# A change to a kernel

A Trainium2 kernel in Tile for eight cores. Each change is traced through the code before it is run; then its result is given, and at the end why.

## The inputs

From the reference program:

~~~python
kernel_name = 'mk_flamingo_gated_d1_seqx_r4_d4dccf'
~~~

The reference program's inputs, by name, type and shape, before any split over the cores:

~~~text
x: bfloat16 [4, 512, 512]
ctx_2048: bfloat16 [4, 1601, 512]
g_xattn: bfloat16 [1]
g_ffn: bfloat16 [1]
L0_ffn_w_gate: bfloat16 [512, 2048]
L0_ffn_w_up: bfloat16 [512, 2048]
L0_ffn_w_down: bfloat16 [2048, 512]
~~~

## The kernel

This version passes the check below.

~~~python
from contextlib import ExitStack
import numpy as np
import ml_dtypes
from concourse import bass, mybir
BF = mybir.dt.bfloat16
F32 = mybir.dt.float32
I32 = mybir.dt.int32
U16 = mybir.dt.uint16
ALU = mybir.AluOpType
ACT = mybir.ActivationFunctionType
ENG = mybir.EngineType
PSUM = bass.MemoryType.PSUM
SCALE = 1.0 / float(np.sqrt(32.0))
NKC = 13
MAGIC = 0x5F3759DF
def input_shard_spec():
    return {
        "x": (("core_a", "core_b"), None, None),
        "ctx_2048": (("core_a", "core_b"), None, None),
    }
def mask_table():
    p = np.arange(128)[:, None]
    pos = np.arange(128)
    loc = (3 - pos // 32) * 32 + pos % 32
    tabs = []
    for par in range(2):
        vis = lambda t: (p <= 2 * t[None, :] + par + 1).astype(np.float32)
        m = [np.tile(vis((loc + 32)[96:]), (1, 4)), np.tile(vis((loc - 32)[:96]), (1, 4)), np.tile(vis((loc - 96)[:32]), (1, 4))]
        tabs.append(np.concatenate(m, 1))
    return np.stack(tabs).astype(ml_dtypes.bfloat16)
def kernel(tc, ins, outs):
    nc = tc.nc
    x, ctx = ins["x"], ins["ctx_2048"]
    wg, wu, wd = ins["L0_ffn_w_gate"], ins["L0_ffn_w_up"], ins["L0_ffn_w_down"]
    out = outs[0]
    pid = nc.partition_id()
    par = nc.snap(pid % 2)
    table = nc.inline_tensor(mask_table(), name="masks")
    eye = nc.inline_tensor(np.eye(128, dtype=np.float32).astype(ml_dtypes.bfloat16), name="eye")
    with ExitStack() as es:
        one = es.enter_context(tc.tile_pool(name="one", bufs=1))
        ppool = es.enter_context(tc.tile_pool(name="pp", bufs=2))
        work = es.enter_context(tc.tile_pool(name="work", bufs=2))
        ps2 = es.enter_context(tc.tile_pool(name="ps2", bufs=2, space=PSUM))
        ps1 = es.enter_context(tc.tile_pool(name="ps1", bufs=1, space=PSUM))
        es.enter_context(tc.manual_schedule(engines={ENG.PE, ENG.Activation, ENG.SP}))
        xin = one.tile([128, 2, 2, 512], BF, name="xin")
        xv = x.rearrange("o (b a r two) d -> a r (o b) two d", b=2, a=4, two=2)
        C = one.tile([128, NKC, 512], BF, name="C")
        cv = ctx.rearrange("o s d -> (o s) d")
        ident = one.tile([128, 128], BF, name="ident")
        def load_x(eng, b, a):
            eng.dma_start(out=xin[32 * a:32 * a + 32, b], in_=xv[3 - a][:, b])
        def load_c(eng, a, b):
            eng.dma_start(out=C[:, a:b, :], in_=cv[a * 128:b * 128, :].rearrange("(k p) d -> p k d", p=128))
        load_x(nc.sync, 0, 0)
        load_x(nc.scalar, 0, 1)
        load_x(nc.sync, 0, 2)
        load_x(nc.scalar, 0, 3)
        load_c(nc.sync, 0, 2)
        nc.scalar.dma_start(out=ident[:], in_=eye[:])
        load_c(nc.sync, 2, 4)
        load_c(nc.scalar, 4, 6)
        cst = one.tile([128, 640], BF, name="cst")
        warm = one.tile([128, 2], F32, name="warm")
        nc.vector.memset(warm[:], 0.0)
        warm2 = one.tile([128, 2], F32, name="warm2")
        nc.scalar.activation(warm2[:], warm[:], ACT.Tanh)
        load_c(nc.sync, 6, 8)
        load_c(nc.sync, 8, 10)
        load_c(nc.sync, 10, 12)
        nc.gpsimd.memset(C[64:128, 12, :], 0.0)
        nc.sync.dma_start(out=C[:65, 12, :], in_=cv[1536:1601, :])
        for a in range(4):
            load_x(nc.sync, 1, a)
        nc.gpsimd.dma_start(out=cst[:], in_=table[:][bass.ds(par, 1)].rearrange("o p f -> (o p) f"))
        gx = one.tile([128, 2], BF, name="gx")
        nc.gpsimd.dma_start(out=gx[:, 0:1], in_=ins["g_xattn"][:].partition_broadcast(128))
        nc.gpsimd.dma_start(out=gx[:, 1:2], in_=ins["g_ffn"][:].partition_broadcast(128))
        Wg = one.tile([128, 4, 2048], BF, name="Wg")
        Wu = one.tile([128, 4, 2048], BF, name="Wu")
        Wd = one.tile([128, 4, 4, 512], BF, name="Wd")
        wgv = wg.rearrange("(k p) i -> p k i", p=128)
        wuv = wu.rearrange("(k p) i -> p k i", p=128)
        wdv = wd.rearrange("(s p c) d -> p s c d", p=128, c=4)
        for s in range(2):
            nc.sync.dma_start(out=Wg[:, 2 * s:2 * s + 2, :], in_=wgv[:, 2 * s:2 * s + 2, :])
            nc.sync.dma_start(out=Wu[:, 2 * s:2 * s + 2, :], in_=wuv[:, 2 * s:2 * s + 2, :])
        for s in range(2):
            nc.sync.dma_start(out=Wd[:, 2 * s:2 * s + 2], in_=wdv[:, 2 * s:2 * s + 2])
        V1 = one.tile([128, NKC, 16, 33], BF, name="V1")
        KT = one.tile([128, 4, NKC * 128], BF, name="KT")
        QT = one.tile([128, 4, 2, 4, 128], BF, name="QT")
        nc.vector.memset(QT[:, :, 0], 0.0)
        nc.gpsimd.memset(QT[:, :, 1], 0.0)
        nc.gpsimd.memset(V1[:, 0:12, :, 32:33], 1.0)
        nc.gpsimd.memset(V1[:, 12, :, 32:33], 0.0)
        nc.gpsimd.memset(V1[0:65, 12, :, 32:33], 1.0)
        P12 = [one.tile([128, 4, 128], BF, name=f"P12_{i}") for i in range(2)]
        for t in P12:
            nc.gpsimd.memset(t[:], 0.0)
        mh = one.tile([128, 1], F32, name="mh")
        nc.gpsimd.memset(mh[:], -0.5)
        tg = one.tile([128, 2], F32, name="tg")
        def v1_copy(k0, k1):
            nc.gpsimd.tensor_copy(V1[:, k0:k1, :, 0:32], C[:, k0:k1, :].rearrange("p k (h d) -> p k h d", d=32))
        def rsqrt_newton(v, name):
            ve = work.tile([128, 1], F32, name=name + "e")
            nc.vector.tensor_scalar(out=ve[:], in0=v, scalar1=1e-5, scalar2=None, op0=ALU.add)
            h = work.tile([128, 1], I32, name=name + "h")
            nc.vector.tensor_scalar(out=h[:], in0=ve[:].bitcast(I32), scalar1=1, scalar2=None, op0=ALU.logical_shift_right)
            y = work.tile([128, 1], F32, name=name + "y")
            nc.vector.tensor_scalar(out=y[:].bitcast(I32), in0=h[:], scalar1=-1.0, scalar2=float(MAGIC), op0=ALU.mult, op1=ALU.add)
            c = 1.0
            for i in range(3):
                u = work.tile([128, 1], F32, name=f"{name}u{i}")
                nc.vector.scalar_tensor_tensor(out=u[:], in0=y[:], scalar=ve[:, 0:1], in1=y[:], op0=ALU.mult, op1=ALU.mult)
                z = work.tile([128, 1], F32, name=f"{name}z{i}")
                nc.vector.scalar_tensor_tensor(out=z[:], in0=u[:], scalar=3.0 * c * c, in1=y[:], op0=ALU.subtract, op1=ALU.mult)
                y = z
                c = -2.0 * c ** 3
            r = work.tile([128, 1], F32, name=name + "r")
            nc.vector.tensor_scalar(out=r[:], in0=y[:], scalar1=1.0 / c, scalar2=None, op0=ALU.mult)
            return r
        def rsqrt_pow(v, name):
            ve = work.tile([128, 1], F32, name=name + "e")
            nc.vector.tensor_scalar(out=ve[:], in0=v, scalar1=1e-5, scalar2=None, op0=ALU.add)
            r = work.tile([128, 1], F32, name=name + "r")
            nc.gpsimd.tensor_tensor(out=r[:], in0=ve[:], in1=mh[:], op=ALU.pow)
            return r
        def ln1(b):
            st = work.tile([128, 6], F32, name="st")
            mv = work.tile([128, 2], F32, name="mv")
            nc.vector.bn_stats(st[:], xin[:, b, bass.ds(par, 1), :].rearrange("p o d -> p (o d)"))
            nc.vector.bn_aggr(mv[:], st[:])
            r = rsqrt_newton(mv[:, 1:2], f"ln1{b}")
            xn = work.tile([128, 512], BF, name="xn")
            nc.vector.tensor_scalar(out=xn[:], in0=xin[:, b, bass.ds(par, 1), :].rearrange("p o d -> p (o d)"), scalar1=mv[:, 0:1], scalar2=r[:, 0:1],
                                    op0=ALU.subtract, op1=ALU.mult)
            return xn
        def q_transposes(xn):
            tp = ps2.tile([128, 4, 128], BF, name="tp", tag="AV")
            for k in range(4):
                nc.tensor.transpose(tp[:, k, :], xn[:, k * 128:(k + 1) * 128], ident[:])
            return tp
        def k_transposes(i):
            n = min(2, NKC - 2 * i)
            T = ps1.tile([128, 2, 4, 128], BF, name="T", tag="GU"[i % 2])
            for kk in range(n):
                for hc in range(4):
                    nc.tensor.transpose(T[:, kk, hc, :], C[:, 2 * i + kk, hc * 128:(hc + 1) * 128], ident[:])
            return T
        def k_evac(i, T, lo, hi, eng):
            n = min(2, NKC - 2 * i)
            src = T[:, 0:n, lo:hi].rearrange("p k c f -> p c k f")
            dst = KT[:, lo:hi, 2 * i * 128:(2 * i + n) * 128].rearrange("p c (k f) -> p c k f", k=n)
            if eng is nc.scalar:
                nc.scalar.copy(dst, src)
            else:
                eng.tensor_copy(dst, src)
        x1 = [one.tile([128, 512], F32, name=f"x1_{b}") for b in range(2)]
        st2 = [one.tile([128, 4, 6], F32, name=f"st2_{b}") for b in range(2)]
        rc = one.tile([128, 2, 16, 1], F32, name="rc")
        steps = [(b, hc, g) for b in range(2) for hc in range(4) for g in range((10 + 2 * b) // 2)]
        Ptile, AVtile = {}, {}
        def step_scores(t):
            b, hc, g = steps[t]
            last = 8 + 2 * b
            if g == 0:
                Ptile[b, hc] = ppool.tile([128, 12, 512], BF, name="P")
            P = Ptile[b, hc]
            S = ps2.tile([128, 2, 512], F32, name="S", tag="S")
            for h in range(2):
                k = 2 * g + h
                if k <= last:
                    nc.tensor.matmul(S[:, h, :], KT[:, hc, k * 128:(k + 1) * 128], QT[:, hc, b].rearrange("p j q -> p (j q)"),
                                     start=True, stop=True)
                else:
                    nc.tensor.matmul(S[:, h, 0:384], KT[:, hc, k * 128:(k + 1) * 128], QT[:, hc, b, :, 0:96],
                                     start=True, stop=True, skip_group_check=True)
                    nc.tensor.matmul(S[:, h, 384:512], KT[:, hc, (k + 1) * 128:(k + 2) * 128], QT[:, hc, b, :, 0:32],
                                     start=True, stop=True, skip_group_check=True)
            nc.scalar.activation(P[:, 2 * g:2 * g + 2, :], S[:], ACT.Exp, scale=SCALE)
            if 2 * g == last:
                pa = P[:, last].rearrange("p (h q) -> p h q", h=4)[:, :, 96:128]
                nc.vector.tensor_tensor(out=pa, in0=pa, in1=cst[:, 0:128].rearrange("p (h q) -> p h q", h=4), op=ALU.mult)
                pb = P[:, last + 1, 0:384]
                nc.vector.tensor_tensor(out=pb, in0=pb, in1=cst[:, 128:512], op=ALU.mult)
                z = P12[hc % 2]
                nc.vector.tensor_tensor(out=z[:, :, 0:32], in0=P[:, last + 1, 384:512].rearrange("p (h q) -> p h q", h=4),
                                        in1=cst[:, 512:640].rearrange("p (h q) -> p h q", h=4), op=ALU.mult)
        def step_values(t):
            b, hc, g = steps[t]
            last = 8 + 2 * b
            if g == 0:
                AVtile[b, hc] = ps2.tile([128, 4, 33], F32, name="AV")
            AV, P, z = AVtile[b, hc], Ptile[b, hc], P12[hc % 2]
            for k in (2 * g, 2 * g + 1) if 2 * g < last else (last, last + 1, last + 2):
                for hh in range(4):
                    n = 128
                    if k <= last:
                        lhs = P[:, k, hh * 128:(hh + 1) * 128]
                    elif k == last + 1:
                        lhs, n = P[:, k, hh * 96:(hh + 1) * 96], 96
                    else:
                        lhs = z[:, hh, :]
                    nc.tensor.matmul(AV[0:n, hh, :], lhs, V1[:, k, hc * 4 + hh, :], start=(k == 0 and hh == 0),
                                     stop=(k == last + 2), skip_group_check=True)
            if 2 * g == last:
                r = rc[:, b, hc * 4:hc * 4 + 4]
                nc.vector.reciprocal(r, AV[:, :, 32:33])
                o1 = work.tile([128, 4, 32], F32, name="o1")
                nc.vector.tensor_tensor(out=o1[:], in0=AV[:, :, 0:32], in1=r.to_broadcast([128, 4, 32]), op=ALU.mult)
                sl = slice(hc * 128, (hc + 1) * 128)
                nc.vector.scalar_tensor_tensor(out=x1[b][:, sl], in0=o1[:].rearrange("p h d -> p (h d)"), scalar=tg[:, 0:1],
                                               in1=xin[:, b, bass.ds(par, 1), sl].rearrange("p o d -> p (o d)"), op0=ALU.mult, op1=ALU.add)
                nc.vector.bn_stats(st2[b][:, hc, :], x1[b][:, sl])
        hT, hs = {}, {}
        def ffn_in(b):
            m2 = work.tile([128, 2], F32, name="m2")
            nc.vector.bn_aggr(m2[:], st2[b][:])
            r2 = rsqrt_pow(m2[:, 1:2], "ln2")
            h2 = work.tile([128, 512], BF, name="h2")
            nc.vector.tensor_scalar(out=h2[:], in0=x1[b][:], scalar1=m2[:, 0:1], scalar2=r2[:, 0:1],
                                    op0=ALU.subtract, op1=ALU.mult)
            return h2
        def ffn_transpose(b, h2):
            tp = ps1.tile([128, 4, 128], BF, name="tp2", tag="G")
            for k in range(4):
                nc.tensor.transpose(tp[:, k, :], h2[:, k * 128:(k + 1) * 128], ident[:])
            hT[b] = work.tile([128, 4, 128], BF, name="hT")
            nc.vector.tensor_copy(hT[b][:], tp[:])
            hs[b] = work.tile([128, 4, 4, 128], BF, name="hs")
        def gate_up(b, s, wide):
            if wide:
                GU = ps2.tile([128, 2, 4, 128], F32, name="GU", tag="S")
                G, U = GU[:, 0], GU[:, 1]
            else:
                G = ps1.tile([128, 4, 128], F32, name="G", tag="G")[:]
                U = ps1.tile([128, 4, 128], F32, name="U", tag="U")[:]
            for ps, W in ((G, Wg), (U, Wu)):
                for c in range(4):
                    for k in range(4):
                        nc.tensor.matmul(ps[:, c, :], W[:, k, 512 * s + c:512 * s + 512:4], hT[b][:, k, :],
                                         start=(k == 0), stop=(k == 3), skip_group_check=True)
                    yield
            h = work.tile([128, 4, 128], BF, name="h")
            a = work.tile([128, 4, 128], BF, name="a")
            if b == 0:
                th = work.tile([128, 4, 128], BF, name="th")
                nc.scalar.activation(th[:], G, ACT.Tanh, scale=0.5)
                a1 = work.tile([128, 4, 128], F32, name="a1")
                nc.vector.scalar_tensor_tensor(out=a1[:], in0=th[:], scalar=1.0, in1=G, op0=ALU.add, op1=ALU.mult)
                nc.vector.tensor_tensor(out=h[:], in0=a1[:], in1=U, op=ALU.mult)
                nc.vector.tensor_scalar(out=a[:].bitcast(U16), in0=h[:].bitcast(U16), scalar1=0x7FFF, scalar2=None, op0=ALU.bitwise_and)
            else:
                a1 = work.tile([128, 4, 128], F32, name="a1")
                nc.scalar.activation(a1[:], G, ACT.Silu)
                nc.vector.tensor_tensor(out=h[:], in0=a1[:], in1=U, op=ALU.mult)
                nc.scalar.activation(a[:], h[:], ACT.Abs)
            M = work.tile([128, 2, 128], BF, name="M")
            m = work.tile([128, 2, 128], BF, name="m")
            nc.vector.tensor_tensor(out=M[:], in0=a[:, 0:2, :], in1=a[:, 2:4, :], op=ALU.max)
            nc.vector.tensor_tensor(out=m[:], in0=a[:, 0:2, :], in1=a[:, 2:4, :], op=ALU.min)
            t1 = work.tile([128, 2, 128], BF, name="t1")
            nc.vector.tensor_tensor(out=t1[:, 0, :], in0=M[:, 0, :], in1=M[:, 1, :], op=ALU.min)
            nc.vector.tensor_tensor(out=t1[:, 1, :], in0=m[:, 0, :], in1=m[:, 1, :], op=ALU.max)
            th2 = work.tile([128, 1, 128], BF, name="th2")
            nc.vector.tensor_tensor(out=th2[:, 0, :], in0=t1[:, 0, :], in1=t1[:, 1, :], op=ALU.max)
            ge = work.tile([128, 4, 128], BF, name="ge")
            nc.vector.tensor_tensor(out=ge[:], in0=a[:], in1=th2[:].to_broadcast([128, 4, 128]), op=ALU.is_ge)
            nc.vector.tensor_tensor(out=hs[b][:, s], in0=ge[:], in1=h[:], op=ALU.mult)
            yield
        def down(b, Y, s, lo, hi):
            for c in range(4):
                nc.tensor.matmul(Y[:, lo:hi], hs[b][:, s, c, :], Wd[:, s, c, lo:hi], start=(s == 0 and c == 0), stop=(s == 3 and c == 3))
        def send(res, n, name):
            every = one.tile([128, 8, n], BF, name="every" + name)
            with tc.collective(replica_groups=[list(range(8))], shared_outs=[every[:]], sems=1) as cc:
                inc = cc.remote_dma_broadcast_einops(every[:], res, remote_sem=cc.sems[0], repeat="R p f -> S p R f")
                cc.wait_inc(cc.sems[0], inc, acquire=[every[:]])
            return every
        def store(b, every, lo, hi):
            ov = out.rearrange("b (g a r two) d -> g a r b two d", g=2, a=4, two=2)
            for a in range(4):
                src = every[32 * a:32 * a + 32, :, 0:hi - lo].rearrange("p (b t) d -> p b t d", t=2)
                if hi - lo == 512:
                    nc.sync.dma_start(out=ov[b, 3 - a].rearrange("r b t d -> r b (t d)"), in_=src.rearrange("p b t d -> p b (t d)"))
                else:
                    for t, eng in enumerate((nc.sync, nc.scalar)):
                        eng.dma_start(out=ov[b, 3 - a][:, :, t, lo:hi], in_=src[:, :, t, :])
        xn0 = ln1(0)
        T = k_transposes(0)
        k_evac(0, T, 0, 1, nc.scalar)
        tp = q_transposes(xn0)
        for j in range(4):
            r = slice(32 * j, 32 * j + 32)
            if j % 2:
                nc.scalar.copy(QT[r, 0, 0, j, :], tp[r, 0])
            else:
                nc.vector.tensor_copy(QT[r, 0, 0, j, :], tp[r, 0])
        T1 = k_transposes(1)
        step_scores(0)
        k_evac(1, T1, 0, 4, nc.vector)
        k_evac(0, T, 1, 4, nc.vector)
        for j in range(4):
            r = slice(32 * j, 32 * j + 32)
            nc.vector.tensor_copy(QT[r, 1:4, 0, j, :], tp[r, 1:4])
        T2 = k_transposes(2)
        step_scores(1)
        k_evac(2, T2, 0, 4, nc.vector)
        for i in range(3):
            v1_copy(2 * i, 2 * i + 2)
        nc.scalar.activation(tg[:], gx[:], ACT.Tanh)
        nc.vector.tensor_scalar(out=tg[:, 1:2], in0=tg[:, 1:2], scalar1=0.5, scalar2=None, op0=ALU.mult)
        n = len(steps)
        late = None
        filler = iter(())
        h2 = {}
        every = {}
        for t in range(n):
            if t + 3 <= 6:
                Tn = k_transposes(t + 3)
                k_evac(t + 3, Tn, 0, 4, nc.vector)
                v1_copy(2 * t + 6, min(2 * t + 8, NKC))
            if t + 2 < n:
                step_scores(t + 2)
            if late is not None:
                step_values(late)
                late = None
            b, hc, g = steps[t]
            if 2 * g == 8 + 2 * b:
                late = t
            else:
                step_values(t)
            if t == 5:
                xn1 = ln1(1)
                warmp = work.tile([128, 1], F32, name="warmp")
                nc.gpsimd.tensor_tensor(out=warmp[:], in0=mh[:], in1=mh[:], op=ALU.mult)
                nc.gpsimd.tensor_tensor(out=warmp[:], in0=warmp[:], in1=mh[:], op=ALU.pow)
            if t == 7:
                tp = q_transposes(xn1)
                for j in range(4):
                    r = slice(32 * j, 32 * j + 32)
                    nc.vector.tensor_copy(QT[r, :, 1, j, :], tp[r])
            if t == 20:
                h2[0] = ffn_in(0)
            if t == 23:
                ffn_transpose(0, h2[0])
                def fill0():
                    for s in range(4):
                        yield from gate_up(0, s, False)
                filler = fill0()
            if t >= 25:
                next(filler, None)
                next(filler, None)
        step_values(late)
        for _ in filler:
            pass
        h2[1] = ffn_in(1)
        Y0 = ps2.tile([128, 512], F32, name="Y0", tag="AV")
        for s in range(3):
            down(0, Y0, s, 0, 512)
        ffn_transpose(1, h2[1])
        down(0, Y0, 3, 0, 512)
        res0 = one.tile([128, 512], BF, name="res0")
        nc.vector.scalar_tensor_tensor(out=res0[:], in0=Y0[:], scalar=tg[:, 1:2], in1=x1[0][:], op0=ALU.mult, op1=ALU.add)
        ev0 = send(res0[:], 512, "0")
        store(0, ev0, 0, 512)
        nc.vector.tensor_scalar(out=tg[:, 1:2], in0=tg[:, 1:2], scalar1=2.0, scalar2=None, op0=ALU.mult)
        for s in range(4):
            for _ in gate_up(1, s, True):
                pass
            if s == 3:
                Y1 = ps2.tile([128, 512], F32, name="Y1", tag="AV")
                for q in range(4):
                    down(1, Y1, q, 0, 256)
                for q in range(4):
                    down(1, Y1, q, 256, 512)
        res1 = one.tile([128, 2, 256], BF, name="res1")
        for i in range(2):
            sl = slice(256 * i, 256 * i + 256)
            nc.vector.scalar_tensor_tensor(out=res1[:, i], in0=Y1[:, sl], scalar=tg[:, 1:2], in1=x1[1][:, sl], op0=ALU.mult, op1=ALU.add)
            ev = send(res1[:, i], 256, f"1{i}")
            store(1, ev, 256 * i, 256 * i + 256)
~~~

## The check

Each version is built for the chip and then run in the instruction-level simulator with its race detector on. The run must end, and the outputs must be finite and agree with the reference within bounds. A version can fail by a data race, a semaphore race, a deadlock, NaN or inf, wrong values, a read of memory that it has not written, or a refusal by the build. The simulator fills memory that was never written with NaN and refuses most reads of bytes that still belong to an earlier tile. Tile gives a tile its slot at its first write; tiles of one tag take their slots in the order in which the code first writes them, while other ready work may be reordered; a deadlock over slots is found when the kernel is built.

## Change 1, to the kernel above

~~~diff
--- before.py
+++ after.py
@@ -4,7 +4,6 @@
 from concourse import bass, mybir
 BF = mybir.dt.bfloat16
 F32 = mybir.dt.float32
-I32 = mybir.dt.int32
 U16 = mybir.dt.uint16
 ALU = mybir.AluOpType
 ACT = mybir.ActivationFunctionType
@@ -12,7 +11,6 @@
 PSUM = bass.MemoryType.PSUM
 SCALE = 1.0 / float(np.sqrt(32.0))
 NKC = 13
-MAGIC = 0x5F3759DF
 def input_shard_spec():
     return {
         "x": (("core_a", "core_b"), None, None),
@@ -43,7 +41,7 @@
         work = es.enter_context(tc.tile_pool(name="work", bufs=2))
         ps2 = es.enter_context(tc.tile_pool(name="ps2", bufs=2, space=PSUM))
         ps1 = es.enter_context(tc.tile_pool(name="ps1", bufs=1, space=PSUM))
-        es.enter_context(tc.manual_schedule(engines={ENG.PE, ENG.Activation, ENG.SP}))
+        es.enter_context(tc.manual_schedule(engines={ENG.PE, ENG.Activation, ENG.DVE, ENG.SP}))
         xin = one.tile([128, 2, 2, 512], BF, name="xin")
         xv = x.rearrange("o (b a r two) d -> a r (o b) two d", b=2, a=4, two=2)
         C = one.tile([128, NKC, 512], BF, name="C")
@@ -62,10 +60,12 @@
         load_c(nc.sync, 2, 4)
         load_c(nc.scalar, 4, 6)
         cst = one.tile([128, 640], BF, name="cst")
-        warm = one.tile([128, 2], F32, name="warm")
-        nc.vector.memset(warm[:], 0.0)
+        mh = one.tile([128, 1], F32, name="mh")
+        nc.gpsimd.memset(mh[:], -0.5)
+        zero = one.tile([128, 512], BF, name="zero")
+        nc.vector.memset(zero[:], 0.0)
         warm2 = one.tile([128, 2], F32, name="warm2")
-        nc.scalar.activation(warm2[:], warm[:], ACT.Tanh)
+        nc.scalar.activation(warm2[:], zero[:, 0:2], ACT.Tanh)
         load_c(nc.sync, 6, 8)
         load_c(nc.sync, 8, 10)
         load_c(nc.sync, 10, 12)
@@ -99,30 +99,10 @@
         P12 = [one.tile([128, 4, 128], BF, name=f"P12_{i}") for i in range(2)]
         for t in P12:
             nc.gpsimd.memset(t[:], 0.0)
-        mh = one.tile([128, 1], F32, name="mh")
-        nc.gpsimd.memset(mh[:], -0.5)
         tg = one.tile([128, 2], F32, name="tg")
         def v1_copy(k0, k1):
             nc.gpsimd.tensor_copy(V1[:, k0:k1, :, 0:32], C[:, k0:k1, :].rearrange("p k (h d) -> p k h d", d=32))
-        def rsqrt_newton(v, name):
-            ve = work.tile([128, 1], F32, name=name + "e")
-            nc.vector.tensor_scalar(out=ve[:], in0=v, scalar1=1e-5, scalar2=None, op0=ALU.add)
-            h = work.tile([128, 1], I32, name=name + "h")
-            nc.vector.tensor_scalar(out=h[:], in0=ve[:].bitcast(I32), scalar1=1, scalar2=None, op0=ALU.logical_shift_right)
-            y = work.tile([128, 1], F32, name=name + "y")
-            nc.vector.tensor_scalar(out=y[:].bitcast(I32), in0=h[:], scalar1=-1.0, scalar2=float(MAGIC), op0=ALU.mult, op1=ALU.add)
-            c = 1.0
-            for i in range(3):
-                u = work.tile([128, 1], F32, name=f"{name}u{i}")
-                nc.vector.scalar_tensor_tensor(out=u[:], in0=y[:], scalar=ve[:, 0:1], in1=y[:], op0=ALU.mult, op1=ALU.mult)
-                z = work.tile([128, 1], F32, name=f"{name}z{i}")
-                nc.vector.scalar_tensor_tensor(out=z[:], in0=u[:], scalar=3.0 * c * c, in1=y[:], op0=ALU.subtract, op1=ALU.mult)
-                y = z
-                c = -2.0 * c ** 3
-            r = work.tile([128, 1], F32, name=name + "r")
-            nc.vector.tensor_scalar(out=r[:], in0=y[:], scalar1=1.0 / c, scalar2=None, op0=ALU.mult)
-            return r
-        def rsqrt_pow(v, name):
+        def rsqrt(v, name):
             ve = work.tile([128, 1], F32, name=name + "e")
             nc.vector.tensor_scalar(out=ve[:], in0=v, scalar1=1e-5, scalar2=None, op0=ALU.add)
             r = work.tile([128, 1], F32, name=name + "r")
@@ -133,7 +113,7 @@
             mv = work.tile([128, 2], F32, name="mv")
             nc.vector.bn_stats(st[:], xin[:, b, bass.ds(par, 1), :].rearrange("p o d -> p (o d)"))
             nc.vector.bn_aggr(mv[:], st[:])
-            r = rsqrt_newton(mv[:, 1:2], f"ln1{b}")
+            r = rsqrt(mv[:, 1:2], f"ln1{b}")
             xn = work.tile([128, 512], BF, name="xn")
             nc.vector.tensor_scalar(out=xn[:], in0=xin[:, b, bass.ds(par, 1), :].rearrange("p o d -> p (o d)"), scalar1=mv[:, 0:1], scalar2=r[:, 0:1],
                                     op0=ALU.subtract, op1=ALU.mult)
@@ -219,7 +199,7 @@
         def ffn_in(b):
             m2 = work.tile([128, 2], F32, name="m2")
             nc.vector.bn_aggr(m2[:], st2[b][:])
-            r2 = rsqrt_pow(m2[:, 1:2], "ln2")
+            r2 = rsqrt(m2[:, 1:2], "ln2")
             h2 = work.tile([128, 512], BF, name="h2")
             nc.vector.tensor_scalar(out=h2[:], in0=x1[b][:], scalar1=m2[:, 0:1], scalar2=r2[:, 0:1],
                                     op0=ALU.subtract, op1=ALU.mult)
@@ -231,46 +211,57 @@
             hT[b] = work.tile([128, 4, 128], BF, name="hT")
             nc.vector.tensor_copy(hT[b][:], tp[:])
             hs[b] = work.tile([128, 4, 4, 128], BF, name="hs")
-        def gate_up(b, s, wide):
+        def gate_up(b, s, wide, post):
             if wide:
                 GU = ps2.tile([128, 2, 4, 128], F32, name="GU", tag="S")
                 G, U = GU[:, 0], GU[:, 1]
             else:
                 G = ps1.tile([128, 4, 128], F32, name="G", tag="G")[:]
                 U = ps1.tile([128, 4, 128], F32, name="U", tag="U")[:]
+            h = work.tile([128, 4, 128], BF, name="h")
+            a = work.tile([128, 4, 128], BF, name="a")
+            a1 = work.tile([128, 4, 128], F32, name="a1")
+            th = work.tile([128, 4, 128], BF, name="th")
+            M = work.tile([128, 2, 128], BF, name="M")
+            m = work.tile([128, 2, 128], BF, name="m")
+            t1 = work.tile([128, 2, 128], BF, name="t1")
+            th2 = work.tile([128, 1, 128], BF, name="th2")
+            ge = work.tile([128, 4, 128], BF, name="ge")
+            silu = b == 1
+            def p0():
+                if silu:
+                    nc.scalar.activation(a1[:], G, ACT.Silu)
+                else:
+                    nc.scalar.activation(th[:], G, ACT.Tanh, scale=0.5)
+            def p1():
+                if not silu:
+                    nc.vector.scalar_tensor_tensor(out=a1[:], in0=th[:], scalar=1.0, in1=G, op0=ALU.add, op1=ALU.mult)
+            def p2():
+                nc.vector.tensor_tensor(out=h[:], in0=a1[:], in1=U, op=ALU.mult)
+                if silu:
+                    nc.scalar.activation(a[:], h[:], ACT.Abs)
+                else:
+                    nc.vector.tensor_scalar(out=a[:].bitcast(U16), in0=h[:].bitcast(U16), scalar1=0x7FFF, scalar2=None, op0=ALU.bitwise_and)
+            def p3():
+                nc.vector.tensor_tensor(out=M[:], in0=a[:, 0:2, :], in1=a[:, 2:4, :], op=ALU.max)
+                nc.vector.tensor_tensor(out=m[:], in0=a[:, 0:2, :], in1=a[:, 2:4, :], op=ALU.min)
+                nc.vector.tensor_tensor(out=t1[:, 0, :], in0=M[:, 0, :], in1=M[:, 1, :], op=ALU.min)
+                nc.vector.tensor_tensor(out=t1[:, 1, :], in0=m[:, 0, :], in1=m[:, 1, :], op=ALU.max)
+                nc.vector.tensor_tensor(out=th2[:, 0, :], in0=t1[:, 0, :], in1=t1[:, 1, :], op=ALU.max)
+            def p4():
+                nc.vector.tensor_tensor(out=ge[:], in0=a[:], in1=th2[:].to_broadcast([128, 4, 128]), op=ALU.is_ge)
+                nc.vector.tensor_tensor(out=hs[b][:, s], in0=ge[:], in1=h[:], op=ALU.mult)
             for ps, W in ((G, Wg), (U, Wu)):
                 for c in range(4):
                     for k in range(4):
                         nc.tensor.matmul(ps[:, c, :], W[:, k, 512 * s + c:512 * s + 512:4], hT[b][:, k, :],
                                          start=(k == 0), stop=(k == 3), skip_group_check=True)
+                    if c == 3:
+                        if W is Wg:
+                            post("g", p0, p1)
+                        else:
+                            post("u", p2, p3, p4)
                     yield
-            h = work.tile([128, 4, 128], BF, name="h")
-            a = work.tile([128, 4, 128], BF, name="a")
-            if b == 0:
-                th = work.tile([128, 4, 128], BF, name="th")
-                nc.scalar.activation(th[:], G, ACT.Tanh, scale=0.5)
-                a1 = work.tile([128, 4, 128], F32, name="a1")
-                nc.vector.scalar_tensor_tensor(out=a1[:], in0=th[:], scalar=1.0, in1=G, op0=ALU.add, op1=ALU.mult)
-                nc.vector.tensor_tensor(out=h[:], in0=a1[:], in1=U, op=ALU.mult)
-                nc.vector.tensor_scalar(out=a[:].bitcast(U16), in0=h[:].bitcast(U16), scalar1=0x7FFF, scalar2=None, op0=ALU.bitwise_and)
-            else:
-                a1 = work.tile([128, 4, 128], F32, name="a1")
-                nc.scalar.activation(a1[:], G, ACT.Silu)
-                nc.vector.tensor_tensor(out=h[:], in0=a1[:], in1=U, op=ALU.mult)
-                nc.scalar.activation(a[:], h[:], ACT.Abs)
-            M = work.tile([128, 2, 128], BF, name="M")
-            m = work.tile([128, 2, 128], BF, name="m")
-            nc.vector.tensor_tensor(out=M[:], in0=a[:, 0:2, :], in1=a[:, 2:4, :], op=ALU.max)
-            nc.vector.tensor_tensor(out=m[:], in0=a[:, 0:2, :], in1=a[:, 2:4, :], op=ALU.min)
-            t1 = work.tile([128, 2, 128], BF, name="t1")
-            nc.vector.tensor_tensor(out=t1[:, 0, :], in0=M[:, 0, :], in1=M[:, 1, :], op=ALU.min)
-            nc.vector.tensor_tensor(out=t1[:, 1, :], in0=m[:, 0, :], in1=m[:, 1, :], op=ALU.max)
-            th2 = work.tile([128, 1, 128], BF, name="th2")
-            nc.vector.tensor_tensor(out=th2[:, 0, :], in0=t1[:, 0, :], in1=t1[:, 1, :], op=ALU.max)
-            ge = work.tile([128, 4, 128], BF, name="ge")
-            nc.vector.tensor_tensor(out=ge[:], in0=a[:], in1=th2[:].to_broadcast([128, 4, 128]), op=ALU.is_ge)
-            nc.vector.tensor_tensor(out=hs[b][:, s], in0=ge[:], in1=h[:], op=ALU.mult)
-            yield
         def down(b, Y, s, lo, hi):
             for c in range(4):
                 nc.tensor.matmul(Y[:, lo:hi], hs[b][:, s, c, :], Wd[:, s, c, lo:hi], start=(s == 0 and c == 0), stop=(s == 3 and c == 3))
@@ -289,6 +280,9 @@
                 else:
                     for t, eng in enumerate((nc.sync, nc.scalar)):
                         eng.dma_start(out=ov[b, 3 - a][:, :, t, lo:hi], in_=src[:, :, t, :])
+        wp = ps1.tile([128, 4, 128], F32, name="wp", tag="U")
+        for i in range(12):
+            nc.tensor.matmul(wp[:].rearrange("p a b -> p (a b)"), zero[:, 0:128], zero[:], start=True, stop=True)
         xn0 = ln1(0)
         T = k_transposes(0)
         k_evac(0, T, 0, 1, nc.scalar)
@@ -299,26 +293,40 @@
                 nc.scalar.copy(QT[r, 0, 0, j, :], tp[r, 0])
             else:
                 nc.vector.tensor_copy(QT[r, 0, 0, j, :], tp[r, 0])
+        step_scores(0)
         T1 = k_transposes(1)
-        step_scores(0)
-        k_evac(1, T1, 0, 4, nc.vector)
+        k_evac(1, T1, 0, 1, nc.vector)
+        step_scores(1)
+        k_evac(1, T1, 1, 4, nc.vector)
         k_evac(0, T, 1, 4, nc.vector)
+        for i in range(3):
+            v1_copy(2 * i, 2 * i + 2)
+        nc.scalar.activation(tg[:], gx[:], ACT.Tanh)
+        T2 = k_transposes(2)
+        k_evac(2, T2, 0, 4, nc.vector)
         for j in range(4):
             r = slice(32 * j, 32 * j + 32)
             nc.vector.tensor_copy(QT[r, 1:4, 0, j, :], tp[r, 1:4])
-        T2 = k_transposes(2)
-        step_scores(1)
-        k_evac(2, T2, 0, 4, nc.vector)
-        for i in range(3):
-            v1_copy(2 * i, 2 * i + 2)
-        nc.scalar.activation(tg[:], gx[:], ACT.Tanh)
         nc.vector.tensor_scalar(out=tg[:, 1:2], in0=tg[:, 1:2], scalar1=0.5, scalar2=None, op0=ALU.mult)
         n = len(steps)
         late = None
         filler = iter(())
         h2 = {}
-        every = {}
+        agenda = {}
+        now = [0]
+        def post(kind, *fs):
+            t = now[0]
+            if kind == "g":
+                agenda.setdefault(t + 1, []).append(fs[0])
+                agenda.setdefault(t + 2, []).append(fs[1])
+            else:
+                for i, f in enumerate(fs):
+                    agenda.setdefault(t + 2 + i, []).append(f)
+        credit = 0.0
         for t in range(n):
+            now[0] = t
+            for f in agenda.pop(t, []):
+                f()
             if t + 3 <= 6:
                 Tn = k_transposes(t + 3)
                 k_evac(t + 3, Tn, 0, 4, nc.vector)
@@ -335,29 +343,34 @@
                 step_values(t)
             if t == 5:
                 xn1 = ln1(1)
-                warmp = work.tile([128, 1], F32, name="warmp")
-                nc.gpsimd.tensor_tensor(out=warmp[:], in0=mh[:], in1=mh[:], op=ALU.mult)
-                nc.gpsimd.tensor_tensor(out=warmp[:], in0=warmp[:], in1=mh[:], op=ALU.pow)
             if t == 7:
                 tp = q_transposes(xn1)
                 for j in range(4):
                     r = slice(32 * j, 32 * j + 32)
                     nc.vector.tensor_copy(QT[r, :, 1, j, :], tp[r])
-            if t == 20:
+            if t == 21:
                 h2[0] = ffn_in(0)
             if t == 23:
                 ffn_transpose(0, h2[0])
                 def fill0():
                     for s in range(4):
-                        yield from gate_up(0, s, False)
+                        yield from gate_up(0, s, False, post)
                 filler = fill0()
-            if t >= 25:
-                next(filler, None)
-                next(filler, None)
+            if t >= 24:
+                credit += 1.35
+                while credit >= 1:
+                    next(filler, None)
+                    credit -= 1
+        now[0] = n
         step_values(late)
+        for f in agenda.pop(n, []):
+            f()
         for _ in filler:
             pass
         h2[1] = ffn_in(1)
+        for t in sorted(agenda):
+            for f in agenda[t]:
+                f()
         Y0 = ps2.tile([128, 512], F32, name="Y0", tag="AV")
         for s in range(3):
             down(0, Y0, s, 0, 512)
@@ -368,18 +381,25 @@
         ev0 = send(res0[:], 512, "0")
         store(0, ev0, 0, 512)
         nc.vector.tensor_scalar(out=tg[:, 1:2], in0=tg[:, 1:2], scalar1=2.0, scalar2=None, op0=ALU.mult)
+        held = []
+        def post1(kind, *fs):
+            fs[0]()
+            if kind == "u":
+                for f in held:
+                    f()
+                held[:] = [fs[2]]
+                fs[1]()
         for s in range(4):
-            for _ in gate_up(1, s, True):
+            for _ in gate_up(1, s, True, post1):
                 pass
-            if s == 3:
-                Y1 = ps2.tile([128, 512], F32, name="Y1", tag="AV")
-                for q in range(4):
-                    down(1, Y1, q, 0, 256)
-                for q in range(4):
-                    down(1, Y1, q, 256, 512)
+        held[0]()
+        Y1 = [ps2.tile([128, 512], F32, name=f"Y1{i}", tag="AV") for i in range(2)]
+        for q in range(4):
+            for i in range(2):
+                down(1, Y1[i], q, 256 * i, 256 * i + 256)
         res1 = one.tile([128, 2, 256], BF, name="res1")
         for i in range(2):
             sl = slice(256 * i, 256 * i + 256)
-            nc.vector.scalar_tensor_tensor(out=res1[:, i], in0=Y1[:, sl], scalar=tg[:, 1:2], in1=x1[1][:, sl], op0=ALU.mult, op1=ALU.add)
+            nc.vector.scalar_tensor_tensor(out=res1[:, i], in0=Y1[i][:, sl], scalar=tg[:, 1:2], in1=x1[1][:, sl], op0=ALU.mult, op1=ALU.add)
             ev = send(res1[:, i], 256, f"1{i}")
             store(1, ev, 256 * i, 256 * i + 256)
~~~

### Trace

1. Hunks in order.
- `I32` and `MAGIC` go. `ENG.DVE` joins `manual_schedule`, so VectorE now issues in code order.
- `warm` is replaced by `zero` [128,512] BF, and the `mh` memset moves up.
- `rsqrt_newton` goes, and both layer norms use `rsqrt` (GpSimd `pow`).
- `gate_up` takes `post`, makes all its work tiles early, and splits its tail into closures `p0`..`p4`.
- `wp` (tag "U") takes 12 matmuls.
- The prologue order of scores, transposes and evacuations changes.
- An agenda and a credit counter drive filler work. `ffn_in(0)` moves from t=20 to t=21.
- `post1`/`held` serve the second half, and Y1 becomes two AV tiles.

2. Names. The uses of `I32` and `MAGIC` were all in the deleted Newton function. `warm` is now `zero[:, 0:2]`, written by `nc.vector.memset(zero[:], 0.0)` just before. `every = {}` is dropped; every other `every` is a local or a parameter. `mh` is written before `ln1` reads it. `post` is defined before `fill0` runs.

3. PSUM space. S is [128,2,512] F32, 2 banks × 2 slots = 4. AV is 1 × 2 = 2. G and U take 1 each. The total is 8, unchanged, since `wp` (2048 bytes) fits the U slot. SBUF gains roughly 1 KiB and loses small Newton tiles.

4. `wp`. Is the operand form legal? lhsT is 128×128 and rhs 128×512, both BF; the output is 512 fp32, exactly one bank. The inputs are zeros that were written. `T1` is the next U tile, and `wp` is touched only by TensorE matmuls earlier in code order, so its slot frees. Nothing reads it.

5. `rsqrt`. VectorE writes `ve`, GpSimd computes `ve ** -0.5`, and VectorE reads `r` as a [P,1] scalar. All are SBUF fp32, so the ban on GpSimd touching PSUM is not met. `ffn_in` already used this form. Each of the names ln10 and ln11 serves one call; ln2 serves two with `bufs=2`. Values stay finite because 1e-5 is added first. The removed `warmp` only exercised `pow`; nothing consumed it.

6. Prologue. Are any scores issued before their KT or QT?
- `step_scores(0)` uses chunks 0 and 1 of hc 0: `k_evac(0, T, 0, 1, nc.scalar)` covers KT columns 0..255, and the j loop fills QT hc 0.
- `step_scores(1)` uses chunks 2 and 3, columns 256..511, from `k_evac(1, T1, 0, 1, nc.vector)`, which is now placed ahead of it.
- `T2` (tag G) needs T0 released; its last reader `k_evac(0, T, 1, 4)` precedes T2 in code.
- QT hc 1..3 are filled before the loop; `step_scores(5)` first needs them at t=3.

7. Loop transposes. At t=0, T3 is evacuated and `step_scores(2)` reads chunks 4 and 5 (T2). At t=2, `step_scores(4)` reads chunks 8, 9 and 10; T5 (10, 11) is emitted at the top of that trip. All sources come first.

8. Can code order on VectorE create a cycle? Masks in `step_scores(t+2)` wait for an exp whose matmuls are already emitted. They also wait for `cst`, an independent DMA. The `tg` scale waits for the Tanh emitted before it, which waits for the gx DMAs. Data waits therefore point backward in code. What remains is slot waits, which point backward too where an old tile's last accessor is emitted before the new tile's first write.

9. AV tag: tp0, AV(0,0), AV(0,1), tp1, and so on. AV(0,1) is first written at t=5 and needs tp0 freed; its copies are in the prologue. tp1 at t=7 needs AV(0,0), evacuated by the late step at t=5. P buffers: the tile for the n-th head group starts at t=5n−2 in b=0, and the tile two groups earlier had its last reader at t=5n−5. No forward wait appears.

10. Agenda arithmetic. There are 44 steps. Credit starts at t=24 at 1.35 per trip, 20 trips, about 27 of 32 advances (26 if rounding falls short). Each s takes 8 advances: G done at the 4th, U at the 8th.
- s=0: G completes at advance 4, when 1.35×3=4.05, t=26. `p0` runs at 27 and `p1` at 28. U completes at advance 8 (8.1, t=29): `p2` 31, `p3` 32, `p4` 33. G(1) starts at advance 9 (t=30), after `p1`. U(1) starts at 13 (t=33), after `p2` at 31.
- s=2: G completes at 20 (t=38), `p1` at 40; G(3) starts at 25 (t=42). U completes at 24 (t=41): `p2` 43, `p3` 44, `p4` 45. U(3) starts at advance 29, in the drain after the loop, after `p2`.

11. Tail. Are any closures lost or misordered? `agenda.pop(n, [])` runs `p3` of s=2. The drain finishes G(3) and U(3) with now=44, posting `p0` at 45, `p1` and `p2` at 46, `p3` at 47, `p4` at 48. The sorted walk gives 45: `p4`(2), `p0`(3); 46: `p1`, `p2`; then `p3`, `p4`. No closure posts during the walk. `down(0, Y0, ...)` follows, so hs[0] has all four slices written in code order.

12. Work tiles, two slots each. `h`(s) lives from `p2` to `p4`; h(s+2) is first written much later. The same holds for `a`, `a1`, `th2` and `ge`. Order of first writes within a tag equals s order. For b=1, `th` is made but never written. A slot comes only at a first write, so it takes none; nothing printed reads it.

13. `ffn_in(0)` at t=21: the last b=0 step is t=19, its values run late at t=20, so st2[0] is complete. The transpose at t=23 uses tag G after T6, which was evacuated at t=3. The filler at t=24 finds hT[0] written.

14. `post1`. For "g" it runs only `p0` (Silu); `p1` does nothing when `silu`. For "u" the order is `p2`(s), `p4`(s−1), `p3`(s). `p4`(s−1) still has a, h and th2 of s−1, since two slots exist. a(s+1) is written after `p4`(s−1). `held[0]()` then runs `p4`(3) before any `down(1, ...)`. Silu on G overlaps U matmuls, but G and U are separate 2 KiB banks of GU, so the collision rule on the Trainium skill's PSUM page is not broken.

15. Y1 pair. Interleaved starts would matter in one bank: the Trainium skill's PSUM page says a second `first_mm` clears the other group's bits. Here `Y1[0]` and `Y1[1]` are different tiles in different banks, each group starting at q=0, c=0. Readers use `Y1[i][:, sl]`, exactly the written half. The slots need Y0 freed; the res0 operation is emitted earlier.

16. Collective internals are not printed; `send` is unchanged, and its sources still come from VectorE writes ahead of it.

17. Weighing: no failure was found. The riskiest access is the reuse of the single G and U slots under fixed VectorE order. It is closed by `agenda.setdefault(t + 2, [])` in `post` together with the 5-advance gap, which spans at least three trips. The unused `th` tile and unseen scheduler internals leave small doubt. The forecast is that the version passes.

Verdict before the run: it passes the check (chance of passing: 88 in 100).

### Result

The version passed the check.

## Why change 1 passed

A near version read memory that it had not written, or went out of bounds:

~~~text
concourse.bass_interp.WorkerFailure: Worker process crashed during simulation: 1 (exit code 1), 2 (exit code 1), 3 (exit code 1), 4 (exit code 1), 5 (exit code 1), 6 (exit code 1), 7 (exit code 1), 8 (exit code 1)
Worker 1 raised RuntimeError: Attempt to read data for sbuf tensor a1_1128 (id: 88) accessed memory that's potentially conflicting with
- a1_851 (line 223, id: 67)
(The other workers' errors are in this exception's `raised`, and on stderr.)
~~~

From that version to this one:

~~~diff
--- before.py
+++ after.py
@@ -319,5 +319,5 @@
             if kind == "g":
                 agenda.setdefault(t + 1, []).append(fs[0])
-                agenda.setdefault(t + 3, []).append(fs[1])
+                agenda.setdefault(t + 2, []).append(fs[1])
             else:
                 for i, f in enumerate(fs):
@@ -394,13 +394,12 @@
                 pass
         held[0]()
-        Y1 = ps2.tile([128, 512], F32, name="Y1", tag="AV")
-        for q in range(3):
-            down(1, Y1, q, 0, 512)
-        down(1, Y1, 3, 0, 256)
-        down(1, Y1, 3, 256, 512)
+        Y1 = [ps2.tile([128, 512], F32, name=f"Y1{i}", tag="AV") for i in range(2)]
+        for q in range(4):
+            for i in range(2):
+                down(1, Y1[i], q, 256 * i, 256 * i + 256)
         res1 = one.tile([128, 2, 256], BF, name="res1")
         for i in range(2):
             sl = slice(256 * i, 256 * i + 256)
-            nc.vector.scalar_tensor_tensor(out=res1[:, i], in0=Y1[:, sl], scalar=tg[:, 1:2], in1=x1[1][:, sl], op0=ALU.mult, op1=ALU.add)
+            nc.vector.scalar_tensor_tensor(out=res1[:, i], in0=Y1[i][:, sl], scalar=tg[:, 1:2], in1=x1[1][:, sl], op0=ALU.mult, op1=ALU.add)
             ev = send(res1[:, i], 256, f"1{i}")
             store(1, ev, 256 * i, 256 * i + 256)
~~~

The change splits each `gate_up` tail into closures and, for b=0, runs them from `agenda` by trip number. The place most easily broken is the drain, `for _ in filler: pass`. There `now[0]` stays at n = 44, so the last slice (s=3) has its "g" and its "u" posted from the same t, with no trip between them. `p1` writes `a1` and `p2` reads it.

Here `agenda.setdefault(t + 2, []).append(fs[1])` puts `p1` at 46, and `agenda.setdefault(t + 2 + i, []).append(f)` puts `p2` at 46 as well. The "g" post comes first, so `p1` stands ahead of `p2` in the list for 46, and `a1` is written before it is read.

The near version had `t + 3` there: `p1` at 47, `p2` at 46. The read of `a1` came first. The message says that `a1_1128` was read over bytes conflicting with `a1_851`; those are likely the tiles of s=3 and s=1, since `a1` has two slots. Slices 0 to 2 would have survived `t + 3`: their `p1` would fall at 29, 35 and 41, before `p2` at 31, 37 and 43.

The rule, from the checker's description and the message, is that most reads of a tile before its write, while its bytes belong to an earlier tile, are refused.

On a chip. No chip run of this version is shown, and a pass in the simulator leaves that open.

The trace in hindsight. Step 11 decided it: it put both drain posts at now=44 and read the list at 46 as "`p1`, `p2`", which is the order that the near version lost. Step 10's recount holds: 1.35 × 20 = 27, U of s=2 done at t=41, `p2` at 43.

Step 17 put the main risk in reuse of the G and U slots. That reuse does hold, but the thinner margin was `p1` before `p2` for s=3, where list order alone decides. Step 16 rested on collective internals that are not printed; the pass settles that for the simulator only, along with step 12's unwritten `th`.

To carry over. When a tail is split into closures posted by a loop counter, recompute the due times for the drain, where the counter stands still, and check that each writer is queued ahead of its reader there, list order included.
